# A change to a kernel

A Trainium2 kernel in raw Bass. Each change is traced through the code before it is run; then its result is given, and at the end why.

## The inputs

From the reference program:

~~~python
kernel_name = 'mk_prb_d1_jaxref_r8_f8fe02'
_drawn_inputs = setup_inputs
def setup_inputs(seed: int=0):
    np.random.seed(seed)
    _w = jnp.asarray
    def _L0_attn_setup():
        import jax, jax.numpy as jnp
        import numpy as np
        B, N, D = (2, 1024, 128)
        H = 16
        HD = D // H
        EPS = 1e-06
        def _feature_map(a):
            return jax.nn.elu(a) + 1.0
        key = jax.random.key(seed)
        ks = jax.random.split(key, 5)
        scale = 1.0 / np.sqrt(D)
        return {'x': jax.random.normal(ks[0], (B, N, D), dtype=jnp.float32), 'Wq': jax.random.normal(ks[1], (D, D), dtype=jnp.float32) * scale, 'Wk': jax.random.normal(ks[2], (D, D), dtype=jnp.float32) * scale, 'Wv': jax.random.normal(ks[3], (D, D), dtype=jnp.float32) * scale, 'Wo': jax.random.normal(ks[4], (D, D), dtype=jnp.float32) * scale}
    _L0_attn_in = _L0_attn_setup()
    def _L0_ffn_setup():
        import jax, jax.numpy as jnp
        import numpy as np
        E, D, F = (8, 128, 512)
        B, S = (4, 256)
        def _layernorm(x, g, b, eps=1e-05):
            mu = jnp.mean(x, axis=-1, keepdims=True)
            var = jnp.var(x, axis=-1, keepdims=True)
            return (x - mu) * jax.lax.rsqrt(var + eps) * g + b
        key = jax.random.key(seed)
        ks = jax.random.split(key, 5)
        return {'input_features': jax.random.normal(ks[0], (B, S, D), jnp.float32), 'centroids': jax.random.normal(ks[1], (E, D), jnp.float32) * 0.1, 'ln_g': jnp.ones((E, D), jnp.float32), 'ln_b': jnp.zeros((E, D), jnp.float32), 'w1': jax.random.normal(ks[2], (E, F, D), jnp.float32) * (1.0 / np.sqrt(D).astype(np.float32)), 'b1': jnp.zeros((E, F), jnp.float32), 'w2': jax.random.normal(ks[3], (E, D, F), jnp.float32) * (1.0 / np.sqrt(F).astype(np.float32)), 'b2': jnp.zeros((E, D), jnp.float32)}
    _L0_ffn_in = _L0_ffn_setup()
    _d = {'L0_attn_x': _L0_attn_in['x'], 'L0_attn_Wq': _L0_attn_in['Wq'], 'L0_attn_Wk': _L0_attn_in['Wk'], 'L0_attn_Wv': _L0_attn_in['Wv'], 'L0_attn_Wo': _L0_attn_in['Wo'], 'L0_ffn_centroids': _L0_ffn_in['centroids'], 'L0_ffn_ln_g': _L0_ffn_in['ln_g'], 'L0_ffn_ln_b': _L0_ffn_in['ln_b'], 'L0_ffn_w1': _L0_ffn_in['w1'], 'L0_ffn_b1': _L0_ffn_in['b1'], 'L0_ffn_w2': _L0_ffn_in['w2'], 'L0_ffn_b2': _L0_ffn_in['b2']}
    _x0 = _d['L0_attn_x']
    _d['L0_attn_x'] = jax.random.normal(jax.random.fold_in(jax.random.key(seed), 1), (16, 256, 128), dtype=_x0.dtype)
    del _x0
    return _d
def setup_inputs(seed=0):
    import zlib
    import numpy as np
    out = dict(_drawn_inputs(seed))
    spreads = {'L0_ffn_ln_g': (1.0, 0.2),
     'L0_ffn_ln_b': (0.0, 0.276),
     'L0_ffn_b1': (0.0, 0.284),
     'L0_ffn_b2': (0.0, 0.1)}
    factors = {'L0_attn_Wq': 7.135, 'L0_attn_Wk': 3.773}
    for name, (base, spread) in spreads.items():
        noise = np.random.default_rng([zlib.crc32(name.encode()), seed]).standard_normal(out[name].shape)
        drawn = base * np.exp(spread * noise) if base else spread * noise
        out[name] = jnp.asarray(drawn.astype(out[name].dtype))
    for name, factor in factors.items():
        out[name] = (out[name] * factor).astype(out[name].dtype)
    return out
~~~

## The kernel

This version passes the check below. Parts that the changes do not touch are left out, as marked.

~~~python
import concourse.bass as bass
from concourse import mybir
from contextlib import ExitStack
def linear_attention_and_routed_experts(
    nc, x_dram, wq_dram, wk_dram, wv_dram, wo_dram, cent_dram, g_dram, b_dram, w1_dram, b1_dram, w2_dram, b2_dram, out_dram,
):
    f32, bf16, f16, i32 = mybir.dt.float32, mybir.dt.bfloat16, mybir.dt.float16, mybir.dt.int32
    ALU = mybir.AluOpType
    ACT = mybir.ActivationFunctionType
    AX = mybir.AxisListType
    P = 128
    NB, NS, D = x_dram.shape
    NTOK = NB * NS
    NT = NTOK // P
    TB = NS // P
    _, FC, E = b1_dram.shape
    F = FC * P
    H = 16
    HD = D // H
    KVW = D + H
    NSTEP = NT + E - 1
    ZW = D + 4
    ZB = ZW + D
    AT_C, AT_ALPHA = D, D + 1
    EPS_LN, EPS_ATT = 1e-5, 1e-6
    CHUNK = (0, 8, 20, 32)
    NCH = len(CHUNK) - 1
    FILLED = 9
    LANE_PARTS = 4
    TC = 12
    XG = 4
    TG = 4
    XN_POOL = 1
    CHOOSE = (0, 16, 28, 32)
    STORES = 4
    NG = NT // TG
    LAG = 1
    V_BANKS = 3
    K_BANKS = 4
    TOKENS_AT = 9
    VALUES_FIRST = 12
    KV_PER_BANK = 3
    AHEAD = 4
    W1_RING = 8
    PARTS = 4
    TH = NT // PARTS
    PER_WORD = 3
    SCALE_LAG = 2
    EARLY = 20
    UNSCATTERED = 24
    LOOK = 3
    ZT_RING = 3
    FFN_AT = NB
    PIECES = 8
    TP = NT // PIECES
    TO_TILES = 1.5 * P * 2.0 ** 23
    WORDS = NSTEP // PER_WORD
# ... lines 58 to 60 left out
    z_dram = nc.dram_tensor("z_rows", (NTOK, ZW), f32, kind="Internal").ap()
    z_t = z_dram.rearrange("(b p j) d -> p b j d", p=P, j=TB)
    zb_dram = nc.dram_tensor("z_base_rows", (NTOK, ZB), f32, kind="Internal").ap()
# ... lines 64 to 66 left out
    with ctx:
        def sb(name, shape, dt=f32):
            return ctx.enter_context(nc.sbuf_tensor(name, shape, dt))
        def sem(name):
            return ctx.enter_context(nc.semaphore(name))
        bank = [ctx.enter_context(nc.psum_tensor(f"bank{i}", [P, 512], f32)) for i in range(8)]
        RANKS, TOKENS, KV = 7, 7, (5, 6, 4, 5, 6, 4)
        ZT, HT = 0, 5
        wq, wk, wo = (sb(n, [P, D]) for n in ("wq", "wk", "wo"))
        cent_wv = sb("cent_wv", [P, E + D])
# ... lines 77 to 80 left out
        ident = sb("ident", [P, P])
        head_mask = sb("head_mask", [P, KVW])
        before = sb("before", [P, P], bf16)
# ... lines 84 to 99 left out
        xnT = sb("xnT", [P, NT * P])
        stats = sb("stats", [P, NT, 6])
        ms_a, ms_b = sb("ms_a", [P, 3, TC]), sb("ms_b", [P, TC])
        mean, var, var_half = (sb(n, [P, NT]) for n in ("mean", "var", "var_half"))
# ... lines 104 to 110 left out
        warm = sb("warm", [P, 1])
        aff_max = sb("aff_max", [P, NT])
        alpha_e = sb("alpha_e", [P, NT])
# ... lines 114 to 130 left out
        word_f, word = sb("word_f", [1, WORDS]), sb("word", [1, WORDS], i32)
        v_all = sb("v_all", [P, NT, E + KVW])
        feat_k = sb("feat_k", [P, NT, D])
        w1_now = feat_k
        kv_all = sb("kv_all", [P, NB, KVW])
        k_neg, k_exp = sb("k_neg", [P, 2, TB * P]), sb("k_exp", [P, K_BANKS, TB * P])
# ... lines 137 to 148 left out
        cent_wv_in, small_in, bias_in, attw_in, w2_in = (sem(n) for n in ("cent_wv_in", "small_in", "bias_in", "attw_in", "w2_in"))
# ... lines 150 to 160 left out
        xt_done, xnT_ready = sem("xt_done"), sem("xnT_ready")
        route, max_ready, sig_exp, chosen_ready, meta_ready = (
            sem(n) for n in ("route", "max_ready", "sig_exp", "chosen_ready", "meta_ready"))
        ranks_done, tok_done, index_ready, expert_ready = (sem(n) for n in ("ranks_done", "tok_done", "index_ready", "expert_ready"))
        lane_ready, tile_val_ready, own_ready = sem("lane_ready"), sem("tile_val_ready"), sem("own_ready")
        v_done, v_copied = sem("v_done"), sem("v_copied")
        k_done, k_neg_ready, k_exp_ready, k_summed, kv_done, kv_ready = (
            sem(n) for n in ("k_done", "k_neg_ready", "k_exp_ready", "k_summed", "kv_done", "kv_ready"))
        q_done, q_neg_ready, q_exp_ready, q_ready = (sem(n) for n in ("q_done", "q_neg_ready", "q_exp_ready", "q_ready"))
# ... lines 170 to 175 left out
        def chunk_of(t):
            return [t < end for end in CHUNK[1:]].index(True)
        def wait_for(eng, s, n):
            if n > 0:
                eng.wait_ge(s, n)
        def hidden_bank(s):
            return 3 - s % 2
        def y_bank(s):
            return 7 - s % 2
        def q_bank(b):
            return bank[1 if b % 2 else (3 if b else 0)]
        def num_bank(b):
            return bank[4 if b % 2 else 7]
        def out_bank(b):
            return bank[{NB - 3: 1, NB - 2: 4, NB - 1: 1}.get(b, 2 if b % 2 else 6)]
        def w1_place(s):
            return w1_now[:, s % W1_RING * FC:(s % W1_RING + 1) * FC, :]
        def one(v, i):
            return v[:, bass.ds(i, 1), 0:D].rearrange("p a d -> p (a d)")
        class Steps:
            def __init__(self, eng):
                self.eng, self.loaded = eng, {}
            def word(self, s):
                w = s // PER_WORD
                if w not in self.loaded:
                    self.loaded[w] = self.eng.value_load(word[0:1, w:w + 1], min_val=0, max_val=256 ** PER_WORD - 1)
                return self.loaded[w], 8 * (s % PER_WORD)
            def expert(self, s):
                v, at = self.word(s)
                return (v >> at) & 7 if at else v & 7
            def tile(self, s):
                v, at = self.word(s)
                return (v >> (at + 3)) & 31
        @block.sync
        def _(sp):
            def load_x(first_t, last_t):
                pairs = slice(first_t // TB, last_t // TB)
                return sp.dma_start(x[:, first_t:last_t, :].rearrange("p (b j) d -> p b j d", j=TB), x_t[:, pairs, :, :])
            for i in range(NT // XG):
                load_x(i * XG, (i + 1) * XG).then_inc(x_in[i], 16)
            for dst, src in ((wk, wk_dram), (wq, wq_dram), (wo, wo_dram)):
                sp.dma_start(dst[:, :], src).then_inc(attw_in, 16)
            for dst, src in ((ln_g, g_dram), (ln_b, b_dram)):
                sp.dma_start(dst[:, :], src).then_inc(small_in, 16)
            sp.dma_start(b1[:, :, :], b1_dram).then_inc(bias_in, 16)
            sp.dma_start(b2[:, :], b2_dram.rearrange("e d -> (e d)").partition_broadcast(P)).then_inc(bias_in, 16)
            sp.dma_start(w2[:, :], w2_dram).then_inc(w2_in, 16)
            sp.wait_ge(aug_ready, 2)
            sp.wait_ge(meta_ready, 2)
            sp.wait_ge(xn_by_pool, NG)
            sp.wait_ge(xn_by_dve, NG)
            for c in range(STORES):
                pairs = slice(c * NB // STORES, (c + 1) * NB // STORES)
                part = slice(c * NT // STORES, (c + 1) * NT // STORES)
                sp.dma_start(z_t[:, pairs, :, :], xn[:, part, :].rearrange("p (b j) d -> p b j d", j=TB)).then_inc(z_out, 16)
            for j in range(TB):
                for c in range(STORES):
                    sp.dma_start(zb_t[:, c * NB // STORES:(c + 1) * NB // STORES, j, 0:ZW],
                                 xn[:, c * NT // STORES + j:(c + 1) * NT // STORES:TB, :]).then_inc(zx_out, 16)
            def fetch_w1(s):
                e = steps.expert(s)
                wait_for(sp, h_done, s - W1_RING + 1)
                sp.dma_start(w1_place(s).rearrange("p c d -> p (c d)"), w1_dram[:, bass.ds(e * F, F)]).then_inc(w1_in[s % W1_RING], 16)
            def store_base(c):
                part = slice(c * TP, (c + 1) * TP)
                sp.wait_ge(base_ready, (c + 1) * TP // TB)
                sp.dma_start(out_t[:, c * TP // TB:(c + 1) * TP // TB, :, :],
                             x[:, part, :].rearrange("p (b j) d -> p b j d", j=TB)).then_inc(base_out, 16)
                for j in range(TB):
                    sp.dma_start(zb_t[:, c * TP // TB:(c + 1) * TP // TB, j, ZW:ZB],
                                 x[:, c * TP + j:(c + 1) * TP:TB, :]).then_inc(zb_out, 16)
            sp.wait_ge(expert_ready, 1)
            sp.wait_ge(kv_done, NB)
            steps = Steps(sp)
            for s in range(W1_RING):
                fetch_w1(s)
            for c in range(PIECES):
                store_base(c)
            for s in range(W1_RING, NSTEP):
                fetch_w1(s)
            sp.wait_ge(base_out, 16 * PIECES)
            sp.wait_ge(y_out, 16 * NT)
# ... lines 258 to 294 left out
            def normalise(gr):
                pool.wait_ge(rstd_ready, chunk_of(gr * TG) + 1)
                for t in range((gr + 1) * TG - XN_POOL, (gr + 1) * TG):
                    last = g.tensor_scalar(xn[:, t, 0:D], x[:, t, :], mean[:, t:t + 1], rstd[:, t:t + 1], ALU.subtract, ALU.mult)
                last.then_inc(xn_by_pool, 1)
# ... lines 300 to 308 left out
            def scale(t):
                pool.wait_ge(gather_in[t % AHEAD], 16 * (t // AHEAD + 1))
                g.tensor_scalar(scaled[:, t, :], rows[:, t, 0:D], rows[:, t, AT_C:AT_C + 1], None, ALU.mult).then_inc(scaled_ready, 1)
# ... lines 312 to 345 left out
        def _(act):
            a = nc.scalar
            def sqrt_of(c):
                part = slice(CHUNK[c], CHUNK[c + 1])
                act.wait_ge(var_ready, c + 1)
                a.activation(std[:, part], var[:, part], ACT.Sqrt, bias=eps_ln[:, 0:1]).then_inc(std_ready, 1)
            def sqrt_of_second():
                act.wait_ge(var_2_ready, 1)
                a.activation(std_2[:, :], var_2[:, :], ACT.Sqrt).then_inc(std_2_ready, 1)
            def copy_xnT(gr):
                act.wait_ge(xt_done, gr + 1)
                a.activation(xnT[:, gr * TG * P:(gr + 1) * TG * P], bank[gr % 2][:, :], ACT.Copy).then_inc(xnT_ready, 1)
            def expand_lanes(q):
                some = slice(q * P // LANE_PARTS, (q + 1) * P // LANE_PARTS)
                a.activation(lane_neg[:, some, :], lane_row[:, some].unsqueeze(2).to_broadcast([P, P // LANE_PARTS, NT]), ACT.Copy)\
                 .then_inc(lane_full, 1)
            def copy_v(b):
                act.wait_ge(v_done, b + 1)
                a.activation(v_all[:, TB * b:TB * (b + 1), 0:E + D],
                             bank[2 + b % V_BANKS][:, 0:TB * (E + D)].rearrange("p (j d) -> p j d", j=TB), ACT.Copy).then_inc(v_copied, 1)
            act.dma_start(cent_wv[:, 0:E], cent_dram).then_inc(cent_wv_in, 16)
            act.dma_start(cent_wv[:, E:E + D], wv_dram).then_inc(cent_wv_in, 16)
            act.wait_ge(rows_ready, 1)
            a.activation(warm[:, :], lane_row[:, 0:1], ACT.Sqrt)
            expand_lanes(0)
            act.wait_ge(eps_ready, 1)
            sqrt_of(0)
            expand_lanes(1)
            expand_lanes(2)
            copy_xnT(0)
            copy_xnT(1)
            sqrt_of(1)
            copy_v(0)
            copy_v(1)
            expand_lanes(3)
            for gr in range(2, NG + LAG):
                if gr < NG:
                    copy_xnT(gr)
                if gr == 2:
                    sqrt_of(2)
                    sqrt_of_second()
                    a.activation(warm[:, :], mean[:, 0:1], ACT.Exp, scale=0.0)
                for j in range(TG // TB):
                    copy_v((gr - LAG) * TG // TB + j)
            act.wait_ge(max_ready, len(CHOOSE) - 1)
            a.activation(alpha_e[:, :], aff_max[:, :], ACT.Exp, scale=-1.0).then_inc(sig_exp, 1)
            def exp_of_k(b):
                part, neg = b % K_BANKS, b % 2
                act.wait_ge(k_done, b + 1)
                wait_for(act, k_summed, b - K_BANKS + 1)
                a.activation(k_neg[:, neg, :], bank[part][:, 0:TB * P], ACT.Relu, scale=-1.0).then_inc(k_neg_ready, 1)
                a.activation(feat_k[:, TB * b:TB * (b + 1), :].rearrange("p j d -> p (j d)"), bank[part][:, 0:TB * P], ACT.Relu)
                act.wait_ge(k_neg_ready, b + 1)
                a.activation(k_exp[:, part, :], k_neg[:, neg, :], ACT.Exp, scale=-1.0).then_inc(k_exp_ready, 1)
            for b in range(NB):
                exp_of_k(b)
            def exp_of_q(b, par):
                act.wait_ge(q_done, b + 1)
                wait_for(act, q_ready, b - 1)
                a.activation(q_neg[:, par, :], q_bank(b)[:, 0:TB * P], ACT.Relu, scale=-1.0).then_inc(q_neg_ready, 1)
                act.wait_ge(q_neg_ready, b + 1)
                a.activation(q_exp[:, par, :], q_neg[:, par, :], ACT.Exp, scale=-1.0).then_inc(q_exp_ready, 1)
            def denominators(b):
                act.wait_ge(num_done, b + 1)
                wait_for(act, rden_ready, b)
                nd = num_bank(b)[:, 0:TB * KVW].rearrange("p (j c) -> p j c", j=TB)
                a.activation(den[:, :, :], nd[:, :, D:KVW], ACT.Copy, bias=EPS_ATT).then_inc(den_ready, 1)
            def copy_headsT(b, par):
                act.wait_ge(ht_done, b + 1)
                a.activation(headsT[:, par, :], bank[HT][:, 0:TB * P], ACT.Copy).then_inc(ht_copied, 1)
            def hidden(s, par, e):
                act.wait_ge(h_done, s + 1)
                for c in range(FC):
                    last = a.activation(hT[:, par, c * P:(c + 1) * P], bank[hidden_bank(s)][:, c * P:(c + 1) * P], ACT.Relu,
                                        bias=b1[:, c, bass.ds(e, 1)])
                last.then_inc(h_ready, 1)
            def copy_rowsT(t):
                if t == 0:
                    act.wait_ge(zx_out, 16 * STORES * TB)
                act.wait_ge(turn_done, t + 1)
                a.activation(rowsT[:, t, 0:D], bank[ZT][:, 0:P], ACT.Copy).then_inc(rowsT_ready, 1)
            act.wait_ge(k_summed, NB - 2)
            act.wait_ge(bias_in, 16 * 2)
            act.wait_ge(expert_ready, 1)
            steps = Steps(act)
            exp_of_q(0, 0)
            exp_of_q(1, 1)
            for j in range(1, FFN_AT + NSTEP):
                s = j - FFN_AT
                if j - 1 < NB:
                    denominators(j - 1)
                if j + 1 < NB:
                    exp_of_q(j + 1, (j + 1) % 2)
                if 0 <= s + LOOK < NT:
                    copy_rowsT(s + LOOK)
                if s >= 0:
                    hidden(s, s % 2, steps.expert(s))
                if 0 <= j - 2 < NB:
# ... lines 444 to 447 left out
        def _(pe):
            t_ = nc.tensor
            pe.wait_ge(ident_ready, 1)
            def transpose_x(gr):
                pe.wait_ge(xn_by_dve, gr + 1)
                pe.wait_ge(xn_by_pool, gr + 1)
                wait_for(pe, xnT_ready, gr - 1)
                for j in range(TG):
                    last = t_.transpose(bank[gr % 2][:, j * P:(j + 1) * P], xn[:, gr * TG + j, 0:D], ident[:, :])
                last.then_inc(xt_done, 1)
            def values(b):
                pe.wait_ge(xnT_ready, TB * b // TG + 1)
                wait_for(pe, v_copied, b - V_BANKS + 1)
                for j in range(TB):
                    t = TB * b + j
                    last = t_.matmul(bank[2 + b % V_BANKS][:, j * (E + D):(j + 1) * (E + D)], xnT[:, t * P:(t + 1) * P], cent_wv[:, :],
                                     start=True, stop=True)
                last.then_inc(v_done, 1)
            for gr in range(NG):
                transpose_x(gr)
                if gr == LAG:
                    pe.wait_ge(cent_wv_in, 16 * 2)
                for b in range((gr - LAG) * TG // TB, (gr - LAG + 1) * TG // TB):
                    if b >= 0:
                        values(b)
            for b in range((NG - LAG) * TG // TB, NB):
                values(b)
            def ranks():
                pe.wait_ge(const_ready, 6)
                pe.wait_ge(chosen_ready, 1)
                hot = chosen[:, :, :].rearrange("p e t -> p (e t)")
                t_.matmul(bank[RANKS][:, 0:E * NT], before[:, :], hot, start=True, stop=True)
                t_.matmul(bank[RANKS][:, E * NT:2 * E * NT], ones[:, :], hot, start=True, stop=True).then_inc(ranks_done, 1)
            def tokens():
                pe.wait_ge(tile_val_ready, 1)
                for t in range(NT):
                    if t % TH == 0:
                        pe.wait_ge(lane_ready, t // TH + 1)
                    last = t_.matmul(bank[TOKENS][:, 0:NT], lane_hot[:, :, t], tile_val[:, :, t],
                                     start=(t == 0), stop=(t == NT - 1))
                last.then_inc(tok_done, 1)
            def project_k(b):
                pe.wait_ge(xnT_ready, NG)
                wait_for(pe, k_exp_ready, b - K_BANKS + 1)
                if 2 <= b < K_BANKS:
                    pe.wait_ge(v_copied, NB)
                for j in range(TB):
                    t = TB * b + j
                    last = t_.matmul(bank[b % K_BANKS][:, j * P:(j + 1) * P], xnT[:, t * P:(t + 1) * P], wk[:, :], start=True, stop=True)
                last.then_inc(k_done, 1)
            def keys_values(b):
                pe.wait_ge(k_summed, b + 1)
                wait_for(pe, kv_ready, (b // KV_PER_BANK - len(KV) // 2 + 1) * KV_PER_BANK)
                at = b % KV_PER_BANK * KVW
                for j in range(TB):
                    last = t_.matmul(bank[KV[b // KV_PER_BANK]][:, at:at + KVW], feat_k[:, TB * b + j, :], v_all[:, TB * b + j, E:E + KVW],
                                     start=(j == 0), stop=(j == TB - 1))
                last.then_inc(kv_done, 1)
            def project_q(b):
                if b <= 2:
                    pe.wait_ge(k_exp_ready, (NB - K_BANKS + 1, NB - K_BANKS + 2, NB)[b])
                wait_for(pe, q_ready, b - 1)
                t_.matmul(q_bank(b)[:, 0:TB * P], wq[:, :], xnT[:, b * (TB * P):(b + 1) * (TB * P)], start=True, stop=True)\
                  .then_inc(q_done, 1)
# ... lines 512 to 523 left out
            def turn_heads(b, par):
                pe.wait_ge(heads_ready, b + 1)
                wait_for(pe, ht_copied, b)
                for j in range(TB):
                    mm = t_.transpose(bank[HT][:, j * P:(j + 1) * P], heads[:, par, j, :], ident[:, :])
                mm.then_inc(ht_done, 1)
            def out_project(b, par):
                pe.wait_ge(ht_copied, b + 1)
                wait_for(pe, base_ready, b - 1)
                if b == NB - 2:
                    pe.wait_ge(heads_ready, NB)
                for j in range(TB):
                    mm = t_.matmul(out_bank(b)[:, j * D:(j + 1) * D], headsT[:, par, j * P:(j + 1) * P], wo[:, :],
                                   start=True, stop=True)
                mm.then_inc(att_done, 1)
# ... lines 539 to 545 left out
            def hidden(s, par):
                pe.wait_ge(zt_ready, s + 1)
                pe.wait_ge(w1_in[s % W1_RING], 16 * (s // W1_RING + 1))
                if s == 1:
                    pe.wait_ge(base_ready, NB - 4)
                for c in range(FC):
                    last = t_.matmul(bank[hidden_bank(s)][:, c * P:(c + 1) * P], w1_now[:, s % W1_RING * FC + c, :], zT[:, s % ZT_RING, :],
                                     start=True, stop=True)
                last.then_inc(h_done, 1)
            def second(s, par, e):
                pe.wait_ge(h_ready, s + 1)
                wait_for(pe, y_own_ready, s - 1)
                if s == 0:
                    pe.wait_ge(heads_ready, NB - 1)
                if s == 1:
                    pe.wait_ge(base_ready, NB - 3)
                for c in range(FC):
                    last = t_.matmul(bank[y_bank(s)][:, 0:D], hT[:, par, c * P:(c + 1) * P],
                                     w2[:, bass.ds(e * (FC * D) + c * D, D)], start=(c == 0), stop=(c == FC - 1))
                last.then_inc(y_done, 1)
            pe.wait_ge(attw_in, 16 * 3)
            pe.wait_ge(aug_ready, 1)
            for b in range(K_BANKS):
                project_k(b)
            ranks()
            for b in range(TOKENS_AT + 1):
                project_k(b + K_BANKS)
                keys_values(b)
            for b in range(TOKENS_AT + 1 + K_BANKS, NB):
                project_k(b)
# ... lines 576 to 585 left out
            for j in range(1, FFN_AT + NSTEP + 1):
# ... lines 587 to 594 left out
                    hidden(s, s % 2)
                if 0 <= j - 2 < NB:
                    turn_heads(j - 2, j % 2)
                if s >= 1:
                    second(s - 1, (s - 1) % 2, steps.expert(s - 1))
                if 0 <= j - 3 < NB:
                    out_project(j - 3, (j - 3) % 2)
        @block.vector
        def _(dve):
            v_ = nc.vector
            def statistics():
                for t in range(NT):
                    if t % XG == 0:
                        dve.wait_ge(x_in[t // XG], 16)
                    ins = v_.bn_stats(stats[:, t, :], x[:, t, :])
                    if t + 1 in CHUNK:
                        ins.then_inc(stat_done, 1)
                    yield
            chained = [0]
            def step(ins, filling):
                chained[0] += 1
                ins.then_inc(chain, 1)
                next(filling, None)
                dve.wait_ge(chain, chained[0])
            def moments(c, filling):
                part = slice(CHUNK[c], CHUNK[c + 1])
                n = CHUNK[c + 1] - CHUNK[c]
                st = stats[:, part, :]
                dve.wait_ge(stat_done, c + 1)
                v_.tensor_tensor(ms_a[:, 0, 0:n], st[:, :, 1], st[:, :, 4], ALU.add)
                v_.tensor_tensor(ms_a[:, 1, 0:n], st[:, :, 1], st[:, :, 4], ALU.subtract)
                step(v_.tensor_tensor(ms_a[:, 2, 0:n], st[:, :, 2], st[:, :, 5], ALU.add), filling)
                v_.tensor_scalar(mean[:, part], ms_a[:, 0, 0:n], 0.5, None, ALU.mult)
                step(v_.scalar_tensor_tensor(ms_b[:, 0:n], ms_a[:, 1, 0:n], 0.25, ms_a[:, 1, 0:n], ALU.mult, ALU.mult), filling)
                v_.scalar_tensor_tensor(var[:, part], ms_a[:, 2, 0:n], 1.0 / D, ms_b[:, 0:n], ALU.mult, ALU.add).then_inc(var_ready, 1)
            def rsqrts(c, filling):
                part = slice(CHUNK[c], CHUNK[c + 1])
                n = CHUNK[c + 1] - CHUNK[c]
                next(filling, None)
                next(filling, None)
                dve.wait_ge(var_ready, c + 1)
                v_.tensor_scalar(var_half[:, part], var[:, part], -0.5, -0.5 * EPS_LN, ALU.mult, ALU.add)
                next(filling, None)
                dve.wait_ge(std_ready, c + 1)
                step(v_.reciprocal(rough[:, part], std[:, part]), filling)
                step(v_.tensor_tensor(nw_a[:, 0:n], rough[:, part], rough[:, part], ALU.mult), filling)
                step(v_.tensor_tensor(nw_b[:, 0:n], nw_a[:, 0:n], var_half[:, part], ALU.mult), filling)
                v_.scalar_tensor_tensor(rstd[:, part], nw_b[:, 0:n], 1.5, rough[:, part], ALU.add, ALU.mult).then_inc(rstd_ready, 1)
                next(filling, None)
                dve.wait_ge(rstd_ready, c + 1)
            def normalise(c):
                for t in range(CHUNK[c], CHUNK[c + 1]):
                    if t % TG < TG - XN_POOL:
                        ins = v_.tensor_scalar(xn[:, t, 0:D], x[:, t, :], mean[:, t:t + 1], rstd[:, t:t + 1], ALU.subtract, ALU.mult)
                        if t % TG == TG - XN_POOL - 1:
                            ins.then_inc(xn_by_dve, 1)
                        yield
            def finish(work):
                for _ in work:
                    pass
# ... lines 655 to 657 left out
            def some(work, n):
                for _ in range(n):
                    next(work)
            seen = statistics()
            some(seen, CHUNK[1])
            moments(0, seen)
            rsqrts(0, seen)
            finish(normalise(0))
            some(seen, CHUNK[2] - CHUNK[1] - FILLED)
            moments(1, seen)
            rsqrts(1, seen)
            rows_1 = normalise(1)
            some(rows_1, TG - XN_POOL)
            finish(seen)
            moments(2, rows_1)
            next(rows_1)
            dve.wait_ge(var_ready, NCH)
            v_.tensor_scalar(var_2[:, :], var[:, :], 1.0 + EPS_LN, EPS_LN * EPS_LN, ALU.mult, ALU.add).then_inc(var_2_ready, 1)
            rsqrts(2, rows_1)
            finish(rows_1)
            finish(normalise(2))
            def second_norm():
                dve.wait_ge(var_2_ready, 1)
                v_.tensor_scalar(var_2_half[:, :], var_2[:, :], -0.5, None, ALU.mult)
                v_.scalar_tensor_tensor(spread[:, :], var[:, :], EPS_LN, rstd[:, :], ALU.add, ALU.mult)
                dve.wait_ge(std_2_ready, 1)
                step(v_.reciprocal(rough_2[:, :], std_2[:, :]), nothing)
                step(v_.tensor_tensor(sq_2[:, :], rough_2[:, :], rough_2[:, :], ALU.mult), nothing)
                step(v_.tensor_tensor(nw_2[:, :], sq_2[:, :], var_2_half[:, :], ALU.mult), nothing)
                step(v_.scalar_tensor_tensor(rstd_2[:, :], nw_2[:, :], 1.5, rough_2[:, :], ALU.add, ALU.mult), nothing)
                v_.tensor_tensor(xn[:, :, AT_C], spread[:, :], rstd_2[:, :], ALU.mult).then_inc(meta_ready, 1)
            steps_done = [0]
            def then(ins):
                steps_done[0] += 1
                ins.then_inc(route, 1)
                dve.wait_ge(route, steps_done[0])
            ahead = upto[:, 0:E * NT].rearrange("p (e t) -> p e t", e=E)
            rank_p = bank[RANKS][:, 0:E * NT].rearrange("p (e t) -> p e t", e=E)
            def choose(c):
                part = slice(CHOOSE[c], CHOOSE[c + 1])
                n = CHOOSE[c + 1] - CHOOSE[c]
                aff = v_all[:, part, 0:E]
                dve.wait_ge(v_copied, CHOOSE[c + 1] // TB)
                v_.tensor_reduce(aff_max[:, part], aff, AX.X, ALU.max).then_inc(max_ready, 1)
                dve.wait_ge(max_ready, c + 1)
                if c == 0:
                    dve.wait_ge(const_ready, 4)
                then(v_.tensor_tensor(rt_a[:, :, part], aff.rearrange("p t e -> p e t"),
                                      aff_max[:, part].unsqueeze(1).to_broadcast([P, E, n]), ALU.is_equal))
                then(v_.tensor_tensor(rt_b[:, :, part], rt_a[:, :, part], rank_e[:, :, part], ALU.mult))
                then(v_.tensor_reduce(first[:, part], rt_b[:, :, part].rearrange("p e t -> p t e"), AX.X, ALU.max))
                last = v_.tensor_tensor(chosen[:, :, part], rank_e[:, :, part], first[:, part].unsqueeze(1).to_broadcast([P, E, n]), ALU.is_equal)
                if c == len(CHOOSE) - 2:
                    last.then_inc(chosen_ready, 1)
            def weights():
                dve.wait_ge(sig_exp, 1)
                then(v_.tensor_scalar(alpha_1[:, :], alpha_e[:, :], 1.0, None, ALU.add))
                v_.reciprocal(xn[:, :, AT_ALPHA:AT_ALPHA + 1], alpha_1[:, :].unsqueeze(2)).then_inc(meta_ready, 1)
            def positions():
                dve.wait_ge(ranks_done, 1)
                total_p = bank[RANKS][:, E * NT:2 * E * NT]
                then(v_.tensor_tensor_scan(upto[:, 1:], ones_f[:, :], total_p, 0.0, ALU.mult, ALU.add))
                then(v_.tensor_tensor(rt_b[:, :, :], ahead, rank_p, ALU.add))
                then(v_.tensor_tensor(rt_a[:, :, :], rt_b[:, :, :], chosen[:, :, :], ALU.mult))
                then(v_.tensor_reduce(pos[:, :], rt_a[:, :, :].rearrange("p e t -> p t e"), AX.X, ALU.add))
                then(v_.tensor_scalar(pos_up[:, :], pos[:, :], -(P - 1) / 2.0, TO_TILES, ALU.add, ALU.add))
                v_.tensor_scalar(hi[:, :], pos_up[:, :], -TO_TILES, None, ALU.add)
                then(v_.scalar_tensor_tensor(lo_neg[:, :], pos_up[:, :], -TO_TILES, pos[:, :], ALU.add, ALU.subtract))
            def hot_tiles():
                dve.wait_ge(starts_full, 2)
                then(v_.tensor_tensor(tile_hot[:, :, :], tile_start[:, :, :], hi[:, :].unsqueeze(1).to_broadcast([P, NT, NT]), ALU.is_equal))
                v_.tensor_tensor(tile_val[:, :, :], tile_hot[:, :, :], token_half[:, :].unsqueeze(1).to_broadcast([P, NT, NT]), ALU.mult)\
                  .then_inc(tile_val_ready, 1)
            def hot_lanes(h):
                dve.wait_ge(lane_full, LANE_PARTS)
                part = slice(h * TH, (h + 1) * TH)
                v_.tensor_tensor(lane_hot[:, :, part], lane_neg[:, :, part], lo_neg[:, part].unsqueeze(1).to_broadcast([P, P, TH]),
                                 ALU.is_equal).then_inc(lane_ready, 1)
            def slot_tokens():
                dve.wait_ge(tok_done, 1)
                v_.tensor_scalar(token_at[:, :], bank[TOKENS][:, 0:NT], float(NTOK // 2), None, ALU.add).then_inc(index_ready, 1)
            def staircase():
                dve.wait_ge(const_ready, 14)
                then(v_.tensor_scalar(starts[:, :], upto[:, NT:(E - 1) * NT + 1:NT], float(NTOK - 1), None, ALU.min))
                then(v_.tensor_tensor(past[:, :, :], reach[:, :, :], starts[:, :].unsqueeze(1).to_broadcast([P, NSTEP, E - 1]), ALU.is_gt))
                v_.tensor_reduce(ex_f[:, :], past[:, :, :], AX.X, ALU.add).then_inc(own_ready, 1)
            def words():
                dve.wait_ge(own_ready, 1)
# ... lines 746 to 749 left out
                then(v_.tensor_reduce(word_f[:, :], code_p[:, :].rearrange("p (w j) -> p w j", j=PER_WORD), AX.X, ALU.add))
                v_.tensor_copy(word[:, :], word_f[:, :]).then_inc(expert_ready, 1)
            def owners():
                then(v_.scalar_tensor_tensor(row_pos[:, :], ex_f[:, :], -float(P), step_pos[:, :], ALU.mult, ALU.add))
                then(v_.tensor_tensor(past[:, :, :], row_pos[:, :].unsqueeze(2).to_broadcast([P, NSTEP, E - 1]),
                                      upto[:, NT:(E - 1) * NT + 1:NT].unsqueeze(1).to_broadcast([P, NSTEP, E - 1]), ALU.is_ge))
                then(v_.tensor_reduce(row_ex[:, :], past[:, :, :], AX.X, ALU.add))
                v_.tensor_tensor(own[:, :], row_ex[:, :], ex_f[:, :], ALU.is_equal).then_inc(own_ready, 1)
            choose(0)
            second_norm()
            for c in range(1, len(CHOOSE) - 2):
                choose(c)
            dve.wait_ge(const_ready, 8)
            v_.tensor_copy(token_half[:, :], token_no[:, :]).then_inc(starts_full, 1)
            choose(len(CHOOSE) - 2)
            weights()
            positions()
            hot_tiles()
# ... lines 768 to 784 left out
            def scale(t):
                dve.wait_ge(gather_in[t % AHEAD], 16 * (t // AHEAD + 1))
                dve.wait_ge(turn_done, t - EARLY + 1)
                v_.tensor_scalar(scaled[:, t % EARLY, :], rows[:, t, 0:D], rows[:, t, AT_C:AT_C + 1], None, ALU.mult).then_inc(scaled_late, 1)
            def add_base(t):
                v_.tensor_tensor(rows[:, t, 0:D], rows[:, t, 0:D], rows[:, t, ZW:ZB], ALU.add).then_inc(late_ready, 1)
# ... lines 791 to 806 left out
            def add_attention(b):
                dve.wait_ge(att_done, b + 1)
                two = x[:, b * TB:(b + 1) * TB, :]
                v_.tensor_tensor(two, out_bank(b)[:, 0:TB * D].rearrange("p (j d) -> p j d", j=TB), two, ALU.add).then_inc(base_ready, 1)
# ... lines 811 to 836 left out
            for j in range(1, FFN_AT + NSTEP + 2):
                s = j - FFN_AT
                if s >= 2:
                    result(s - 2, s % 2, steps.expert(s - 2), steps.tile(s - 2))
                if -2 <= s < 0:
                    turned(s + 2, steps.expert(s + 2), steps.tile(s + 2))
# ... lines 843 to 846 left out
                if s >= 2:
                    accumulate(s - 2, s % 2, steps.tile(s - 2))
                if 2 <= s + 2 < NSTEP:
                    turned(s + 2, steps.expert(s + 2), steps.tile(s + 2))
                if EARLY <= s + LOOK + 2 < NT:
                    scale(s + LOOK + 2)
                    add_base(s + LOOK + 2)
                if 0 <= j - 3 < NB:
                    add_attention(j - 3)
                if s == 1:
                    owners()
                    dve.wait_ge(own_ready, 2)
                if 0 <= s + 3 < NSTEP:
                    steps.word(s + 3)
def kernel(L0_attn_x, L0_attn_Wq, L0_attn_Wk, L0_attn_Wv, L0_attn_Wo, L0_ffn_centroids, L0_ffn_ln_g, L0_ffn_ln_b,
           L0_ffn_w1, L0_ffn_b1, L0_ffn_w2, L0_ffn_b2):
    import numpy as np
    import concourse.bacc as bacc
    from concourse.bass_utils import run_bass_kernel_spmd
    P = 128
    x = np.ascontiguousarray(L0_attn_x)
    w1, b1, w2 = (np.asarray(v) for v in (L0_ffn_w1, L0_ffn_b1, L0_ffn_w2))
    E, F, D = w1.shape
    C = F // P
    laid = {
        "x": x,
        "wqT": np.asarray(L0_attn_Wq).T, "wkT": np.asarray(L0_attn_Wk).T,
        "wvT": np.asarray(L0_attn_Wv).T, "woT": np.asarray(L0_attn_Wo).T,
        "centT": np.asarray(L0_ffn_centroids).T, "gT": np.asarray(L0_ffn_ln_g).T, "bT": np.asarray(L0_ffn_ln_b).T,
        "w1T": w1.transpose(2, 0, 1).reshape(D, E * F),
        "b1T": b1.reshape(E, C, P).transpose(2, 1, 0),
        "w2T": w2.reshape(E, D, C, P).transpose(3, 0, 2, 1).reshape(P, E * C * D),
        "b2": np.asarray(L0_ffn_b2),
    }
    nc = bacc.Bacc("TRN2", target_bir_lowering=False, num_devices=1)
    arrays, args = {}, []
    for name, a in laid.items():
        a = np.ascontiguousarray(a)
        arrays["in_" + name] = a
        args.append(nc.dram_tensor("in_" + name, a.shape, mybir.dt.from_np(a.dtype), kind="ExternalInput").ap())
    args.append(nc.dram_tensor("out", x.shape, mybir.dt.from_np(x.dtype), kind="ExternalOutput").ap())
    linear_attention_and_routed_experts(nc, *args)
    r = run_bass_kernel_spmd(nc, [arrays], core_ids=[0])
    return r.results[0]["out"]
~~~

## The check

Each version is built for the chip and then run in the instruction-level simulator with its race detector on. The run must end, and the outputs must be finite and agree with the reference within bounds. A version can fail by a data race, a semaphore race, a deadlock, NaN or inf, wrong values, a read of memory that it has not written, or a refusal by the build. The simulator fills memory that was never written with NaN and refuses most reads of bytes that still belong to an earlier tile.

## Change 1, to the kernel above

~~~diff
--- before.py
+++ after.py
@@ -25,18 +25,22 @@
     EPS_LN, EPS_ATT = 1e-5, 1e-6
     CHUNK = (0, 8, 20, 32)
     NCH = len(CHUNK) - 1
-    FILLED = 9
+    FILLED = 8
     LANE_PARTS = 4
     TC = 12
     XG = 4
     TG = 4
     XN_POOL = 1
-    CHOOSE = (0, 16, 28, 32)
+    CHOOSE = (0, 16, 32)
+    V_BY_DVE = (11, 13, 15)
+    WORDS_AT = 10
     STORES = 4
     NG = NT // TG
     LAG = 1
     V_BANKS = 3
     K_BANKS = 4
+    K_EARLY = 2
+    WAKING = 16
     TOKENS_AT = 9
     VALUES_FIRST = 12
     KV_PER_BANK = 3
@@ -47,7 +51,7 @@
     PER_WORD = 3
     SCALE_LAG = 2
     EARLY = 20
-    UNSCATTERED = 24
+    UNSCATTERED = 27
     LOOK = 3
     ZT_RING = 3
     FFN_AT = NB
@@ -163,7 +167,7 @@
             sem(n) for n in ("route", "max_ready", "sig_exp", "chosen_ready", "meta_ready"))
         ranks_done, tok_done, index_ready, expert_ready = (sem(n) for n in ("ranks_done", "tok_done", "index_ready", "expert_ready"))
         lane_ready, tile_val_ready, own_ready = sem("lane_ready"), sem("tile_val_ready"), sem("own_ready")
-        v_done, v_copied = sem("v_done"), sem("v_copied")
+        v_done, v_copied, v_by_dve = sem("v_done"), sem("v_copied"), sem("v_by_dve")
         k_done, k_neg_ready, k_exp_ready, k_summed, kv_done, kv_ready = (
             sem(n) for n in ("k_done", "k_neg_ready", "k_exp_ready", "k_summed", "kv_done", "kv_ready"))
         q_done, q_neg_ready, q_exp_ready, q_ready = (sem(n) for n in ("q_done", "q_neg_ready", "q_exp_ready", "q_ready"))
@@ -178,10 +182,24 @@
         def wait_for(eng, s, n):
             if n > 0:
                 eng.wait_ge(s, n)
+        def values_up_to(eng, b):
+            by_dve = [n <= b for n in V_BY_DVE].count(True)
+            wait_for(eng, v_copied, b + 1 - by_dve)
+            wait_for(eng, v_by_dve, by_dve)
+        def values_of(eng, b):
+            by_dve = [n <= b for n in V_BY_DVE].count(True)
+            if b in V_BY_DVE:
+                eng.wait_ge(v_by_dve, by_dve)
+            else:
+                eng.wait_ge(v_copied, b + 1 - by_dve)
         def hidden_bank(s):
             return 3 - s % 2
         def y_bank(s):
             return 7 - s % 2
+        def v_bank(b):
+            return bank[4 - b % V_BANKS]
+        def k_bank(b):
+            return bank[5 + b if b < K_EARLY else b % K_BANKS]
         def q_bank(b):
             return bank[1 if b % 2 else (3 if b else 0)]
         def num_bank(b):
@@ -362,42 +380,45 @@
             def copy_v(b):
                 act.wait_ge(v_done, b + 1)
                 a.activation(v_all[:, TB * b:TB * (b + 1), 0:E + D],
-                             bank[2 + b % V_BANKS][:, 0:TB * (E + D)].rearrange("p (j d) -> p j d", j=TB), ACT.Copy).then_inc(v_copied, 1)
-            act.dma_start(cent_wv[:, 0:E], cent_dram).then_inc(cent_wv_in, 16)
-            act.dma_start(cent_wv[:, E:E + D], wv_dram).then_inc(cent_wv_in, 16)
+                             v_bank(b)[:, 0:TB * (E + D)].rearrange("p (j d) -> p j d", j=TB), ACT.Copy).then_inc(v_copied, 1)
             act.wait_ge(rows_ready, 1)
             a.activation(warm[:, :], lane_row[:, 0:1], ACT.Sqrt)
             expand_lanes(0)
+            act.dma_start(cent_wv[:, 0:E], cent_dram).then_inc(cent_wv_in, 16)
+            act.dma_start(cent_wv[:, E:E + D], wv_dram).then_inc(cent_wv_in, 16)
+            expand_lanes(1)
+            expand_lanes(2)
             act.wait_ge(eps_ready, 1)
             sqrt_of(0)
-            expand_lanes(1)
-            expand_lanes(2)
+            expand_lanes(3)
             copy_xnT(0)
             copy_xnT(1)
             sqrt_of(1)
             copy_v(0)
             copy_v(1)
-            expand_lanes(3)
             for gr in range(2, NG + LAG):
                 if gr < NG:
                     copy_xnT(gr)
-                if gr == 2:
-                    sqrt_of(2)
-                    sqrt_of_second()
-                    a.activation(warm[:, :], mean[:, 0:1], ACT.Exp, scale=0.0)
                 for j in range(TG // TB):
-                    copy_v((gr - LAG) * TG // TB + j)
-            act.wait_ge(max_ready, len(CHOOSE) - 1)
-            a.activation(alpha_e[:, :], aff_max[:, :], ACT.Exp, scale=-1.0).then_inc(sig_exp, 1)
+                    b = (gr - LAG) * TG // TB + j
+                    if b not in V_BY_DVE:
+                        copy_v(b)
+                    if b == 2:
+                        sqrt_of(2)
+                        sqrt_of_second()
+            a.activation(warm[:, :], mean[:, 0:1], ACT.Exp, scale=0.0)
             def exp_of_k(b):
                 part, neg = b % K_BANKS, b % 2
                 act.wait_ge(k_done, b + 1)
                 wait_for(act, k_summed, b - K_BANKS + 1)
-                a.activation(k_neg[:, neg, :], bank[part][:, 0:TB * P], ACT.Relu, scale=-1.0).then_inc(k_neg_ready, 1)
-                a.activation(feat_k[:, TB * b:TB * (b + 1), :].rearrange("p j d -> p (j d)"), bank[part][:, 0:TB * P], ACT.Relu)
+                a.activation(k_neg[:, neg, :], k_bank(b)[:, 0:TB * P], ACT.Relu, scale=-1.0).then_inc(k_neg_ready, 1)
+                a.activation(feat_k[:, TB * b:TB * (b + 1), :].rearrange("p j d -> p (j d)"), k_bank(b)[:, 0:TB * P], ACT.Relu)
                 act.wait_ge(k_neg_ready, b + 1)
                 a.activation(k_exp[:, part, :], k_neg[:, neg, :], ACT.Exp, scale=-1.0).then_inc(k_exp_ready, 1)
-            for b in range(NB):
+            exp_of_k(0)
+            act.wait_ge(max_ready, len(CHOOSE) - 1)
+            a.activation(alpha_e[:, :], aff_max[:, :], ACT.Exp, scale=-1.0).then_inc(sig_exp, 1)
+            for b in range(1, NB):
                 exp_of_k(b)
             def exp_of_q(b, par):
                 act.wait_ge(q_done, b + 1)
@@ -432,12 +453,14 @@
             exp_of_q(1, 1)
             for j in range(1, FFN_AT + NSTEP):
                 s = j - FFN_AT
+                if 0 <= s + LOOK < NT:
+                    copy_rowsT(s + LOOK)
                 if j - 1 < NB:
                     denominators(j - 1)
                 if j + 1 < NB:
                     exp_of_q(j + 1, (j + 1) % 2)
-                if 0 <= s + LOOK < NT:
-                    copy_rowsT(s + LOOK)
+                if j == WORDS_AT:
+                    steps.word(0)
                 if s >= 0:
                     hidden(s, s % 2, steps.expert(s))
                 if 0 <= j - 2 < NB:
@@ -448,6 +471,8 @@
         def _(pe):
             t_ = nc.tensor
             pe.wait_ge(ident_ready, 1)
+            for _ in range(WAKING):
+                t_.matmul(v_bank(0)[:, 0:P], ident[:, :], ident[:, :], start=True, stop=True)
             def transpose_x(gr):
                 pe.wait_ge(xn_by_dve, gr + 1)
                 pe.wait_ge(xn_by_pool, gr + 1)
@@ -457,12 +482,23 @@
                 last.then_inc(xt_done, 1)
             def values(b):
                 pe.wait_ge(xnT_ready, TB * b // TG + 1)
-                wait_for(pe, v_copied, b - V_BANKS + 1)
+                if b >= V_BANKS:
+                    values_of(pe, b - V_BANKS)
                 for j in range(TB):
                     t = TB * b + j
-                    last = t_.matmul(bank[2 + b % V_BANKS][:, j * (E + D):(j + 1) * (E + D)], xnT[:, t * P:(t + 1) * P], cent_wv[:, :],
+                    last = t_.matmul(v_bank(b)[:, j * (E + D):(j + 1) * (E + D)], xnT[:, t * P:(t + 1) * P], cent_wv[:, :],
                                      start=True, stop=True)
                 last.then_inc(v_done, 1)
+            def project_k(b):
+                pe.wait_ge(xnT_ready, 1 if b < K_EARLY else NG)
+                if b >= K_EARLY + K_BANKS:
+                    pe.wait_ge(k_exp_ready, b - K_BANKS + 1)
+                if K_EARLY <= b < K_BANKS:
+                    values_of(pe, NB - 2 if b == 2 else NB - 3)
+                for j in range(TB):
+                    t = TB * b + j
+                    last = t_.matmul(k_bank(b)[:, j * P:(j + 1) * P], xnT[:, t * P:(t + 1) * P], wk[:, :], start=True, stop=True)
+                last.then_inc(k_done, 1)
             for gr in range(NG):
                 transpose_x(gr)
                 if gr == LAG:
@@ -470,6 +506,10 @@
                 for b in range((gr - LAG) * TG // TB, (gr - LAG + 1) * TG // TB):
                     if b >= 0:
                         values(b)
+                if gr == LAG:
+                    pe.wait_ge(attw_in, 16 * 3)
+                    for b in range(K_EARLY):
+                        project_k(b)
             for b in range((NG - LAG) * TG // TB, NB):
                 values(b)
             def ranks():
@@ -486,17 +526,10 @@
                     last = t_.matmul(bank[TOKENS][:, 0:NT], lane_hot[:, :, t], tile_val[:, :, t],
                                      start=(t == 0), stop=(t == NT - 1))
                 last.then_inc(tok_done, 1)
-            def project_k(b):
-                pe.wait_ge(xnT_ready, NG)
-                wait_for(pe, k_exp_ready, b - K_BANKS + 1)
-                if 2 <= b < K_BANKS:
-                    pe.wait_ge(v_copied, NB)
-                for j in range(TB):
-                    t = TB * b + j
-                    last = t_.matmul(bank[b % K_BANKS][:, j * P:(j + 1) * P], xnT[:, t * P:(t + 1) * P], wk[:, :], start=True, stop=True)
-                last.then_inc(k_done, 1)
             def keys_values(b):
                 pe.wait_ge(k_summed, b + 1)
+                if b == 0:
+                    values_up_to(pe, NB - 1)
                 wait_for(pe, kv_ready, (b // KV_PER_BANK - len(KV) // 2 + 1) * KV_PER_BANK)
                 at = b % KV_PER_BANK * KVW
                 for j in range(TB):
@@ -563,13 +596,13 @@
                     last = t_.matmul(bank[y_bank(s)][:, 0:D], hT[:, par, c * P:(c + 1) * P],
                                      w2[:, bass.ds(e * (FC * D) + c * D, D)], start=(c == 0), stop=(c == FC - 1))
                 last.then_inc(y_done, 1)
-            pe.wait_ge(attw_in, 16 * 3)
             pe.wait_ge(aug_ready, 1)
-            for b in range(K_BANKS):
+            for b in range(K_EARLY, K_EARLY + K_BANKS):
                 project_k(b)
             ranks()
             for b in range(TOKENS_AT + 1):
-                project_k(b + K_BANKS)
+                if b >= K_EARLY:
+                    project_k(b + K_BANKS)
                 keys_values(b)
             for b in range(TOKENS_AT + 1 + K_BANKS, NB):
                 project_k(b)
@@ -595,10 +628,12 @@
                     hidden(s, s % 2)
                 if 0 <= j - 2 < NB:
                     turn_heads(j - 2, j % 2)
+                if 0 <= j - 3 < NB:
+                    out_project(j - 3, (j - 3) % 2)
+                if j == WORDS_AT:
+                    steps.word(0)
                 if s >= 1:
                     second(s - 1, (s - 1) % 2, steps.expert(s - 1))
-                if 0 <= j - 3 < NB:
-                    out_project(j - 3, (j - 3) % 2)
         @block.vector
         def _(dve):
             v_ = nc.vector
@@ -616,14 +651,14 @@
                 ins.then_inc(chain, 1)
                 next(filling, None)
                 dve.wait_ge(chain, chained[0])
-            def moments(c, filling):
+            def moments(c, filling, until_there):
                 part = slice(CHUNK[c], CHUNK[c + 1])
                 n = CHUNK[c + 1] - CHUNK[c]
                 st = stats[:, part, :]
                 dve.wait_ge(stat_done, c + 1)
                 v_.tensor_tensor(ms_a[:, 0, 0:n], st[:, :, 1], st[:, :, 4], ALU.add)
                 v_.tensor_tensor(ms_a[:, 1, 0:n], st[:, :, 1], st[:, :, 4], ALU.subtract)
-                step(v_.tensor_tensor(ms_a[:, 2, 0:n], st[:, :, 2], st[:, :, 5], ALU.add), filling)
+                step(v_.tensor_tensor(ms_a[:, 2, 0:n], st[:, :, 2], st[:, :, 5], ALU.add), until_there)
                 v_.tensor_scalar(mean[:, part], ms_a[:, 0, 0:n], 0.5, None, ALU.mult)
                 step(v_.scalar_tensor_tensor(ms_b[:, 0:n], ms_a[:, 1, 0:n], 0.25, ms_a[:, 1, 0:n], ALU.mult, ALU.mult), filling)
                 v_.scalar_tensor_tensor(var[:, part], ms_a[:, 2, 0:n], 1.0 / D, ms_b[:, 0:n], ALU.mult, ALU.add).then_inc(var_ready, 1)
@@ -660,16 +695,16 @@
                     next(work)
             seen = statistics()
             some(seen, CHUNK[1])
-            moments(0, seen)
+            moments(0, seen, nothing)
             rsqrts(0, seen)
             finish(normalise(0))
             some(seen, CHUNK[2] - CHUNK[1] - FILLED)
-            moments(1, seen)
+            moments(1, seen, seen)
             rsqrts(1, seen)
             rows_1 = normalise(1)
             some(rows_1, TG - XN_POOL)
             finish(seen)
-            moments(2, rows_1)
+            moments(2, rows_1, rows_1)
             next(rows_1)
             dve.wait_ge(var_ready, NCH)
             v_.tensor_scalar(var_2[:, :], var[:, :], 1.0 + EPS_LN, EPS_LN * EPS_LN, ALU.mult, ALU.add).then_inc(var_2_ready, 1)
@@ -697,7 +732,7 @@
                 part = slice(CHOOSE[c], CHOOSE[c + 1])
                 n = CHOOSE[c + 1] - CHOOSE[c]
                 aff = v_all[:, part, 0:E]
-                dve.wait_ge(v_copied, CHOOSE[c + 1] // TB)
+                values_up_to(dve, CHOOSE[c + 1] // TB - 1)
                 v_.tensor_reduce(aff_max[:, part], aff, AX.X, ALU.max).then_inc(max_ready, 1)
                 dve.wait_ge(max_ready, c + 1)
                 if c == 0:
@@ -755,13 +790,19 @@
                                       upto[:, NT:(E - 1) * NT + 1:NT].unsqueeze(1).to_broadcast([P, NSTEP, E - 1]), ALU.is_ge))
                 then(v_.tensor_reduce(row_ex[:, :], past[:, :, :], AX.X, ALU.add))
                 v_.tensor_tensor(own[:, :], row_ex[:, :], ex_f[:, :], ALU.is_equal).then_inc(own_ready, 1)
+            def copy_v(b):
+                dve.wait_ge(v_done, b + 1)
+                v_.tensor_copy(v_all[:, TB * b:TB * (b + 1), 0:E + D],
+                               v_bank(b)[:, 0:TB * (E + D)].rearrange("p (j d) -> p j d", j=TB)).then_inc(v_by_dve, 1)
             choose(0)
+            copy_v(V_BY_DVE[0])
             second_norm()
-            for c in range(1, len(CHOOSE) - 2):
+            for b in V_BY_DVE[1:]:
+                copy_v(b)
+            for c in range(1, len(CHOOSE) - 1):
                 choose(c)
             dve.wait_ge(const_ready, 8)
             v_.tensor_copy(token_half[:, :], token_no[:, :]).then_inc(starts_full, 1)
-            choose(len(CHOOSE) - 2)
             weights()
             positions()
             hot_tiles()
@@ -851,11 +892,13 @@
                 if EARLY <= s + LOOK + 2 < NT:
                     scale(s + LOOK + 2)
                     add_base(s + LOOK + 2)
-                if 0 <= j - 3 < NB:
-                    add_attention(j - 3)
+                if j == WORDS_AT:
+                    steps.word(0)
                 if s == 1:
                     owners()
                     dve.wait_ge(own_ready, 2)
+                if 0 <= j - 3 < NB:
+                    add_attention(j - 3)
                 if 0 <= s + 3 < NSTEP:
                     steps.word(s + 3)
 def kernel(L0_attn_x, L0_attn_Wq, L0_attn_Wk, L0_attn_Wv, L0_attn_Wo, L0_ffn_centroids, L0_ffn_ln_g, L0_ffn_ln_b,
~~~

### Trace

**Step 1, the hunks in order.**
- Constants: FILLED 9→8, CHOOSE (0,16,32), new V_BY_DVE, WORDS_AT, K_EARLY, WAKING; UNSCATTERED 24→27.
- New semaphore `v_by_dve`; helpers `values_up_to`, `values_of`, `v_bank` (banks 4,3,2), `k_bank` (5, 6, then b%4).
- ACT: the cent_wv DMAs, `expand_lanes`, `sqrt_of(2)`, `sqrt_of_second`, the Exp warm-up and `alpha_e` move; copies 11, 13, 15 are skipped; `copy_rowsT` moves first in its loop; `steps.word(0)` is loaded at j=10.
- PE: 16 waking matmuls into bank 4; `project_k(0)`, `(1)` early; new waits; `out_project` before `second`; early word.
- DVE: `moments` gets `until_there`; three value copies; `choose` in two parts; `add_attention` after `owners`; early word.

**Step 2, sizes.** x is (16,256,128): NB=16, NT=32, TB=2, NG=8, E=8, KVW=144. b1's layout gives FC=4. `TB*(E+D)` is 272 fp32, within one bank of 512.

**Step 3, does the statistics generator still cover chunk 1?** `some(seen, 8)` issues t=0..7, so stat_done reaches 1. `moments(0, seen, nothing)` advances `seen` once, at the ms_b step. `rsqrts(0)` advances it 2+1+3+1=7 times. That gives 8, then `some(seen, 12-8)` gives 4: 8+8+4=20, t=19 is issued and stat_done reaches 2. `moments(1)` waits for exactly 2. It then advances 2 and `rsqrts(1)` 7, to t=28, and `finish(seen)` ends at 31, which brings stat_done to 3. FILLED=8 agrees. With no filler at the first step, the wait on `chain` still stands before `mean` reads ms_a, and it is on the third of three in-order Vector instructions.

**Step 4, counts of the value copies.** ACT copies 0..10, 12, 14: thirteen increments. DVE copies 11, 13, 15: three.
- `values(3)` waits for `values_of(0)`: v_copied>=1. Bank 4 was last used by b=0.
- `values(13)`: `values_of(10)`, v_copied>=11, which is copy 10.
- `values(14)`: `values_of(11)`, v_by_dve>=1. Bank 2, last used by 11.
- `values(15)`: `values_of(12)`, 12+1-1=12, the twelfth ACT copy, which is b=12. Bank 4.

Each wait names the copy that empties the bank. Each semaphore has one incrementing engine and rises in order. `values_up_to(pe, 15)` asks for 13 and 3, the exact totals.

**Step 5, can the ACT and DVE copies collide or be misaddressed?** The DVE reads bank 2 (11), 3 (13), 4 (15); ACT reads 3 (10), 4 (12), 2 (14). Copy 14 follows values(14), which waited for copy 11. Copy 13 follows values(13), which waited for copy 10. Copy 15 follows values(15), which waited for copy 12. Simultaneous readers are therefore in different banks. The new `v_.tensor_copy` has one PSUM input and an SBUF output, both [128,2,136] fp32, legal on the Vector engine. Its destination columns 0:136 are those ACT wrote before.

**Step 6, does the DVE's place in the chain close a cycle?** `choose(0)` needs v_copied>=8, so ACT copies 0..7. ACT runs `sqrt_of(2)` now after `copy_v(2)`. Does copy_v(2) need something behind chunk 2's std? values(2) sits behind `transpose_x(2)`, which needs xn_by_dve>=3. `some(rows_1, 3)` normalises t=8,9,10 and increments it to 3 before `moments(2)`. The Pool's t=11 needs rstd_ready>=2. Nothing there needs std 3. Then var_ready 3 and var_2_ready come from the DVE before `rsqrts(2)` waits for std_ready 3. Later, copy_v(11) waits v_done>=12, which needs ACT copy 8; `second_norm` needs std_2_ready, already given; copy_v(13) and (15) need ACT copies 10 and 12. ACT's waits through copy 14 need only PE, which at values(14) needs DVE copy 11. No cycle.

**Step 7, early keys.** `project_k(0)` and `(1)` read xnT tiles 0..3, all in group 0: xnT_ready>=1 suffices. wk is covered by attw_in 48, the full count of three DMAs, so no shared-semaphore partial count passes. Banks 5 and 6 are otherwise first written by `keys_values(0)` and `(3)`, which wait for k_summed 1 and 4. The summing code is left out; the passing kernel also relies on k_summed following k_exp_ready.

k=2 uses bank 2: last value there is 14, `values_of(NB-2)` gives v_copied>=13. k=3 uses bank 3: last is 13, v_by_dve>=2. k=4 and 5 use banks 0 and 1, emptied by xnT_ready>=8. k=6 reuses bank 2 after k_exp_ready>=3; k=15 reuses bank 3 after 12. The issue order is 0,1, 2..5, 6..13 (b=2..9), 14,15: every block once, so k_done keeps its meaning. Bank 4 is first used by keys_values(6), behind the wait at b==0 for copy 15. `project_q` waits 13, 14, 16 match keys 12, 13, 15 in banks 0, 1, 3.

**Step 8, waking matmuls.** ident is covered by `ident_ready`, awaited one line earlier. Output is [128,128] in bank 4. values(0) writes there later with start=True on the same engine; the Trainium skill's PSUM page says matmuls start and complete in program order. No other engine has touched the bank by then.

**Step 9, ACT's start.** `expand_lanes(1..3)` now run without the eps_ready wait. They read lane_row, whose writer is left out; `rows_ready` still precedes them all, and lane_full still reaches 4. `alpha_e` waits max_ready>=2, the number of `choose` calls. exp_of_k(0) before it needs only k_done 1. chosen_ready comes with c==1, the last part. `token_half` is still written before `hot_tiles`.

**Step 10, reordered main loops.** ACT j=13: `copy_rowsT(0)` now precedes `denominators(12)`. Could turn_done 1 need denominators(12)? turn_rows is left out; printed PE order puts `turn_heads(11)` after `hidden`'s place, and that needs heads of 11, whose denominators came at ACT j=12. No printed cycle.

PE j=17: hidden(1), turn_heads(15), out_project(14), second(0). out_project(14) waits base_ready>=13, from DVE j=15, and heads_ready>=16, already required by turn_heads(15). j=18: out_project(15) waits base_ready>=14, from DVE j=16, itself fed by out_project(13) at PE j=16. DVE j=18's result(0) needs second(0), not add_attention(15). DVE j=17 `owners` waits on its own route increments only. Banks: out_project(14) uses bank 4 after heads 15; 15 uses bank 1 after base 13; second(0) uses bank 7 behind heads_ready 15. headsT's slot for b is rewritten only after turn_heads(b), which follows out_project(b-2) on PE.

**Step 11, early words.** ACT waits expert_ready before its Steps. The set-up lines of PE and DVE are left out; whether the PE awaits expert_ready before j=10 cannot be read. The cache `if w not in self.loaded` makes later uses reuse the value. UNSCATTERED's uses (the scatter code) are left out too, as is any Pool use of v_copied.

**Step 12, weighing.** No printed line gives a fault. The riskiest new access is `project_k(3)` into bank 3 while DVE copy 13 may still read it; `values_of(pe, 13)`, v_by_dve>=2, closes it. The residual risk is UNSCATTERED=27 and the unseen waits. The forecast is that the version passes.

Verdict before the run: it passes the check (chance of passing: 80 in 100).

### Result

The version passed the check. It also gave the right result on a Trainium2 chip.

## Why change 1 passed

A near version deadlocked:

~~~text
DeadlockException: Deadlock detected!
simulate(): machine quiescent with 41 timeline(s) still parked — deadlock:
  core 0 I-2697: parked on SemWait { wait: SyncWait { sync_type: semaphore, id: 142, ant_name: Some("xn_by_dve"), wait_mode: sem_ge_imm, wait_value: Some(3), wait_reg: None }, receive_overhead_ns: 12 }
  core 0 I-4987: parked on SemWait { wait: SyncWait { sync_type: semaphore, id: 138, ant_name: Some("stat_done"), wait_mode: sem_ge_imm, wait_value: Some(2), wait_reg: None }, receive_overhead_ns: 7 }
[cut]
~~~

From that version to this one:

~~~diff
--- before.py
+++ after.py
@@ -26,5 +26,5 @@
     CHUNK = (0, 8, 20, 32)
     NCH = len(CHUNK) - 1
-    FILLED = 9
+    FILLED = 8
     LANE_PARTS = 4
     TC = 12
~~~

The tightest place is the count of `bn_stats` that fill the waits of chunk 0. `moments(1, seen, seen)` first waits for `stat_done` 2, and only t=19 raises it, because `t + 1 in CHUNK` holds at 8 and 20. The wait stands on the queue that must issue t=19, so nothing else can free it.

The change makes chunk 0's first `step` fill with `nothing`. Chunk 0 then supplies 1 statistic in `moments` and 2+1+3+1=7 in `rsqrts`. With `FILLED = 8`, `some(seen, CHUNK[2] - CHUNK[1] - FILLED)` gives 12-8=4, and 8+8+4=20 reaches t=19.

The near version kept `FILLED = 9`: 8+8+3=19, so t=18 was the last and `stat_done` stayed at 1. Its message shows that wait: `stat_done` parked at 2. The `xn_by_dve` wait for 3 is likely `transpose_x(2)`; the Vector engine stopped after chunk 0 had given two. In the kernel before the change, `moments(0, seen)` filled twice, so 8+9+3=20 held with 9.

The rule comes from the code and the message: in one in-order instruction stream, an increment must be issued before the wait that needs it.

The trace in hindsight. Step 3 decided it: its 8+8+4=20 is exactly what the near version misses by one. It takes `nothing` as an empty filler; that definition is left out, and the near version's deadlock agrees with it.

Step 9 is false in "`expand_lanes(1..3)` now run without the eps_ready wait": only 1 and 2 do; `expand_lanes(3)` follows `act.wait_ge(eps_ready, 1)`.

Step 7 leaned on the left-out summing code and closed it by "the passing kernel also relies". Steps 9, 10 and 11 rested partly on left-out lines too: the `lane_row` writer, `turn_rows`, the set-up waits and the `UNSCATTERED` uses. The pass in the simulator and the right result on the chip settle these doubts for this version's runs. Step 12 named `project_k(3)` riskiest, not the fill count.

To carry over. Where filler work from a generator is placed between steps and a constant states how much was used, recount the `next` calls after any filler is swapped, and check that the instruction carrying the increment is issued before the same engine's wait for it.
